# A change to a kernel

A Trainium2 kernel in Tile for eight cores. Each change is traced through the code before it is run; then its result is given, and at the end why.

## The reference

~~~python
import numpy as np
import jax
import jax.numpy as jnp
def _softmax(x, axis=-1):
    return jax.nn.softmax(x, axis=axis)
def _gelu(x):
    return jax.nn.gelu(x, approximate=True)
def _silu(x):
    return jax.nn.silu(x)
def _sigmoid(x):
    return jax.nn.sigmoid(x)
def _layernorm(x, axis=-1, eps=1e-5):
    m = jnp.mean(x, axis=axis, keepdims=True)
    v = jnp.var(x, axis=axis, keepdims=True)
    return (x - m) / jnp.sqrt(v + eps)
def _scatter_add(tgt, idx, src, axis=0):
    return tgt.at[idx].add(src)
def _segment_sum(src, seg, n):
    return jax.ops.segment_sum(src, seg, n)
kernel_name = 'mk_conv_preact_d2_conv_nhwc16_8150a6'
def setup_float32(seed: int = 0):
    np.random.seed(seed)
    _w = jnp.asarray
    def _rec_inputs():
        import jax
        import jax.numpy as jnp
        _gk = jax.random.key(0)
        x = -7.109e-05 + 0.9999 * jax.random.normal(jax.random.fold_in(_gk, 1), (64, 256, 256, 16), jnp.float32)
        return x
    x = _rec_inputs()
    def _L0_conv_setup():
        import jax, jax.numpy as jnp
        import numpy as np
        from jax import lax
        N, H, W, C = (64, 256, 256, 16)
        O, K = (16, 3)
        key = jax.random.key(0)
        k_in, k_u, k_v, k_w = jax.random.split(key, 4)
        u = jax.random.normal(k_u, (O, K), dtype=jnp.float32) * np.sqrt(2.0 / (O + K)).astype(np.float32)
        v = jax.random.normal(k_v, (O, K), dtype=jnp.float32) * np.sqrt(2.0 / (O + K)).astype(np.float32)
        w = jax.random.normal(k_w, (O, C), dtype=jnp.float32) * np.sqrt(2.0 / (O + C)).astype(np.float32)
        b = jnp.zeros((O,), dtype=jnp.float32)
        inputs = jax.random.normal(k_in, (N, H, W, C), dtype=jnp.float32)
        return {'inputs': inputs, 'u': u, 'v': v, 'w': w, 'b': b}
    _L0_conv_all = _L0_conv_setup()
    _L0_conv_in = {k: v for k, v in _L0_conv_all.items() if k in ('u', 'v', 'w', 'b', )}
    del _L0_conv_all
    def _L1_conv_setup():
        import jax, jax.numpy as jnp
        import numpy as np
        from jax import lax
        N, H, W, C = (64, 256, 256, 16)
        O, K = (16, 3)
        key = jax.random.key(0)
        k_in, k_u, k_v, k_w = jax.random.split(key, 4)
        u = jax.random.normal(k_u, (O, K), dtype=jnp.float32) * np.sqrt(2.0 / (O + K)).astype(np.float32)
        v = jax.random.normal(k_v, (O, K), dtype=jnp.float32) * np.sqrt(2.0 / (O + K)).astype(np.float32)
        w = jax.random.normal(k_w, (O, C), dtype=jnp.float32) * np.sqrt(2.0 / (O + C)).astype(np.float32)
        b = jnp.zeros((O,), dtype=jnp.float32)
        inputs = jax.random.normal(k_in, (N, H, W, C), dtype=jnp.float32)
        return {'inputs': inputs, 'u': u, 'v': v, 'w': w, 'b': b}
    _L1_conv_all = _L1_conv_setup()
    _L1_conv_in = {k: v for k, v in _L1_conv_all.items() if k in ('u', 'v', 'w', 'b', )}
    del _L1_conv_all
    return {
        "x": x,
        "L0_conv_u": _L0_conv_in["u"],
        "L0_conv_v": _L0_conv_in["v"],
        "L0_conv_w": _L0_conv_in["w"],
        "L0_conv_b": _L0_conv_in["b"],
        "L1_conv_u": _L1_conv_in["u"],
        "L1_conv_v": _L1_conv_in["v"],
        "L1_conv_w": _L1_conv_in["w"],
        "L1_conv_b": _L1_conv_in["b"],
    }
def reference_float32(x, L0_conv_u, L0_conv_v, L0_conv_w, L0_conv_b, L1_conv_u, L1_conv_v, L1_conv_w, L1_conv_b):
    import jax
    import jax.numpy as jnp
    def _L0_conv_ref(inputs, u, v, w, b):
        import jax, jax.numpy as jnp
        import numpy as np
        from jax import lax
        N, H, W, C = (64, 256, 256, 16)
        O, K = (16, 3)
        kern = jnp.einsum('lj,lk,li->ijkl', u, w, v)
        out = lax.conv_general_dilated(inputs, kern, window_strides=(1, 1), padding='SAME', dimension_numbers=('NHWC', 'HWIO', 'NHWC'))
        return jax.nn.relu(out + b)
    def _L1_conv_ref(inputs, u, v, w, b):
        import jax, jax.numpy as jnp
        import numpy as np
        from jax import lax
        N, H, W, C = (64, 256, 256, 16)
        O, K = (16, 3)
        kern = jnp.einsum('lj,lk,li->ijkl', u, w, v)
        out = lax.conv_general_dilated(inputs, kern, window_strides=(1, 1), padding='SAME', dimension_numbers=('NHWC', 'HWIO', 'NHWC'))
        return jax.nn.relu(out + b)
    def _gn(v, G=8, eps=1e-5):
        B_, H_, W_, C_ = v.shape
        g = v.reshape(B_, H_, W_, G, C_ // G)
        m = jnp.mean(g, axis=(1, 2, 4), keepdims=True)
        s = jnp.var(g, axis=(1, 2, 4), keepdims=True)
        return ((g - m) / jnp.sqrt(s + eps)).reshape(v.shape)
    def _ln_c(v, eps=1e-6):
        m = jnp.mean(v, axis=-1, keepdims=True)
        s = jnp.var(v, axis=-1, keepdims=True)
        return (v - m) / jnp.sqrt(s + eps)
    def _ln_t(v, eps=1e-5):
        m = jnp.mean(v, axis=-1, keepdims=True)
        s = jnp.var(v, axis=-1, keepdims=True)
        return (v - m) / jnp.sqrt(s + eps)
    def _to_tokens(v):
        B_, H_, W_, C_ = v.shape
        return v.reshape(B_, H_ * W_, C_)
    def _from_tokens(t, like):
        return t.reshape(like.shape)
    x = x + _L0_conv_ref(_gn(x), L0_conv_u, L0_conv_v, L0_conv_w, L0_conv_b)
    x = x + _L1_conv_ref(_gn(x), L1_conv_u, L1_conv_v, L1_conv_w, L1_conv_b)
    return x
_drawn_inputs = setup_float32
def setup_float32(seed=0):
    import zlib
    import numpy as np
    out = dict(_drawn_inputs(seed))
    spreads = {'L0_conv_b': (0.0, 0.1), 'L1_conv_b': (0.0, 0.1)}
    factors = {}
    for name, (base, spread) in spreads.items():
        noise = np.random.default_rng([zlib.crc32(name.encode()), seed]).standard_normal(out[name].shape)
        drawn = base * np.exp(spread * noise) if base else spread * noise
        out[name] = jnp.asarray(drawn.astype(out[name].dtype))
    for name, factor in factors.items():
        out[name] = (out[name] * factor).astype(out[name].dtype)
    return out
def setup_inputs():
    return {k: jnp.asarray(v).astype(jnp.bfloat16) for k, v in setup_float32(0).items()}
def reference(**inputs):
    out = reference_float32(**{k: v.astype(jnp.float32) for k, v in inputs.items()})
    return jax.tree.map(lambda v: v.astype(jnp.bfloat16), out)
~~~

## The kernel

This version passes the check below.

~~~python
from contextlib import ExitStack
import numpy as np
from concourse import mybir, bass
from concourse.libnrt import PhysicalAddress, get_dma_mask_from_physical, logical_to_physical_core_id
F32 = mybir.dt.float32
BF = mybir.dt.bfloat16
ALU = mybir.AluOpType
ACTF = mybir.ActivationFunctionType
POOL = mybir.EngineType.Pool
PERIODS = 9
GRAMS = 1
TAILS = 2
def input_shard_spec():
    return {}
def _tables():
    p = np.arange(128)
    r, wi, c = p // 64, (p // 16) % 4, p % 16
    mc = (c[:, None] == np.arange(16)[None]).astype(np.float32)
    wo = np.arange(6) - 1
    mu = np.zeros((128, 3, 6), np.float32)
    for j in range(3):
        mu[:, j, :] = (wi[:, None] - wo[None] + 1) == j
    mv = np.zeros((128, 3, 3), np.float32)
    for i in range(3):
        for ro in range(2):
            mv[:, i, ro] = (r - ro + 1) == i
        mv[:, i, 2] = np.where(r == 0, i == 2, i == 0)
    mg = ((c // 2)[:, None] == np.arange(8)[None]).astype(np.float32)
    sel = ((c // 2)[:, None] == (c // 2)[None]).astype(np.float32) / 131072
    ident = np.eye(128, dtype=np.float32)
    return np.concatenate([a.reshape(128, -1) for a in (mc, mu, mv, mg, sel, ident)], axis=1)
def kernel(tc, ins, outs):
    nc = tc.nc
    x, out = ins["x"], outs[0]
    ov = out[:].rearrange("n (p r) w c -> n p r (w c)", r=2)
    pid = nc.sync.partition_id()
    tab = _tables()
    tabd = nc.inline_tensor(tab, name="tables")
    groups = [list(range(8))]
    def image(k, r):
        if k < 4:
            return 8 * k + r
        if k < 8:
            return 31 + 7 * (k - 4) + r if r else None
        return {1: 61, 2: 62, 3: 63, 4: 60}.get(r)
    def image_index(k):
        if k < 4:
            return pid + 8 * k
        if k < 8:
            return pid + (31 + 7 * (k - 4))
        return (pid & 3) + 60
    with (
        tc.sbuf_pool(name="const", bufs=1) as const,
        tc.sbuf_pool(name="xp", bufs=1) as xp,
        tc.sbuf_pool(name="op", bufs=1) as op,
        tc.sbuf_pool(name="sm", bufs=2) as sm,
        tc.sbuf_pool(name="sm1", bufs=1) as sm1,
        tc.psum_pool(name="ptp", bufs=2) as ptp,
        tc.psum_pool(name="pcv", bufs=3) as pcv,
        ExitStack() as late,
    ):
        setup_pool = tc.sbuf_pool(name="setup", bufs=1)
        su = setup_pool.__enter__()
        nc.scalar.preload_act_table(ACTF.Sqrt)
        X = {}
        XB = [xp.tile([128, 2, 4096], BF, name=f"x{i}") for i in range(4)]
        def load(k, parts):
            X[k] = XB[k % 4]
            src = x[bass.ds(image_index(k), 1)].rearrange("n (p r) w c -> (n p) r (w c)", r=2)
            def go():
                n = 4096 // parts
                for h in range(parts):
                    nc.sync.dma_start(out=X[k][:, :, h * n : (h + 1) * n], in_=src[:, :, h * n : (h + 1) * n])
            if k < 4:
                go()
            else:
                with tc.If(pid > 0):
                    go()
        load(0, 4)
        T = su.tile([128, tab.shape[1]], F32, name="T")
        nc.scalar.dma_start(out=T[:], in_=tabd[:])
        us = su.tile([128, 2, 16, 3], BF, name="us")
        vs = su.tile([128, 2, 16, 3], BF, name="vs")
        ws = su.tile([128, 2, 16, 16], BF, name="ws")
        bs = su.tile([128, 2, 16], BF, name="bs")
        for L in range(2):
            eng = nc.sync if L else nc.scalar
            for t, nm in ((us, "u"), (vs, "v"), (ws, "w")):
                src = ins[f"L{L}_conv_{nm}"][:, :].flatten().rearrange("(o f) -> o f", o=1)
                eng.dma_start(out=t[:, L].rearrange("p a b -> p (a b)"), in_=src.broadcast_to([128, src.shape[1]]))
            src = ins[f"L{L}_conv_b"][:].rearrange("(o f) -> o f", o=1)
            eng.dma_start(out=bs[:, L], in_=src.broadcast_to([128, 16]))
        for k in range(1, 4):
            load(k, 2)
        o = 0
        mc = T[:, o : o + 16]
        o += 16
        mu = T[:, o : o + 18].rearrange("p (j w) -> p j w", j=3)
        o += 18
        mv = T[:, o : o + 9].rearrange("p (i r) -> p i r", i=3)
        o += 9
        mgt = const.tile([128, 8], F32, name="mgt")
        nc.gpsimd.tensor_copy(out=mgt[:], in_=T[:, o : o + 8])
        o += 8
        sel = const.tile([128, 128], F32, name="sel")
        nc.gpsimd.tensor_copy(out=sel[:], in_=T[:, o : o + 128])
        o += 128
        ident = const.tile([128, 128], BF, name="ident")
        nc.gpsimd.tensor_copy(out=ident[:], in_=T[:, o : o + 128])
        diag = const.tile([128, 64], BF, name="diag")
        nc.gpsimd.tensor_tensor(out=diag[:], in0=T[:, o : o + 64], in1=T[:, o + 64 : o + 128], op=ALU.add)
        ones = const.tile([128, 128], BF, name="ones")
        nc.gpsimd.memset(ones[:], 1.0 / 64)
        onesf = const.tile([128, 128], F32, name="onesf")
        nc.gpsimd.memset(onesf[:], 1.0 / 128)
        epst = const.tile([128, 1], F32, name="epst")
        nc.gpsimd.memset(epst[:], 1e-5)
        CUTS = {3: (0, 2, 4, 6), 2: (0, 4, 8), 5: (0, 2, 4, 6, 7, 8)}
        wts = {}
        for n, cuts in CUTS.items():
            wts[n] = const.tile([128, n], F32, name=f"wt{n}")
            for i in range(n):
                nc.gpsimd.memset(wts[n][:, i : i + 1], (cuts[i + 1] - cuts[i]) / 16.0)
        junk = const.tile([128, 2, 128, 2], BF, name="junk")
        XTs = [const.tile([128, 64, 132], BF, name=f"xt{i}") for i in range(2)]
        for xt in XTs:
            nc.gpsimd.memset(xt[:, :, 1:2], 0.0)
            nc.gpsimd.memset(xt[:, :, 130:131], 0.0)
        Ws, brow = [], []
        def build_weights(L):
            wm = su.tile([128, 16, 16], F32, name="wm")
            nc.gpsimd.tensor_tensor(out=wm[:], in0=ws[:, L], in1=mc.unsqueeze(1).broadcast_to([128, 16, 16]), op=ALU.mult)
            A = su.tile([128, 16], F32, name="A")
            for h in (8, 4, 2):
                nc.gpsimd.tensor_tensor(out=wm[:, :, :h], in0=wm[:, :, :h], in1=wm[:, :, h : 2 * h], op=ALU.add)
            nc.gpsimd.tensor_tensor(out=A[:], in0=wm[:, :, 0], in1=wm[:, :, 1], op=ALU.add)
            U = su.tile([128, 6, 16], F32, name="U")
            V = su.tile([128, 3, 16], F32, name="V")
            for dst, m, src, n in ((U, mu, us, 6), (V, mv, vs, 3)):
                for j in range(3):
                    a = m[:, j, :].unsqueeze(2).broadcast_to([128, n, 16])
                    b = src[:, L, :, j].unsqueeze(1).broadcast_to([128, n, 16])
                    if j == 0:
                        nc.gpsimd.tensor_tensor(out=dst[:], in0=a, in1=b, op=ALU.mult)
                    else:
                        t = su.tile([128, 6, 16], F32, name="tmpw")
                        nc.gpsimd.tensor_tensor(out=t[:, :n], in0=a, in1=b, op=ALU.mult)
                        nc.gpsimd.tensor_tensor(out=dst[:], in0=dst[:], in1=t[:, :n], op=ALU.add)
            nc.gpsimd.tensor_tensor(out=V[:], in0=V[:], in1=A[:].unsqueeze(1).broadcast_to([128, 3, 16]), op=ALU.mult)
            W = const.tile([128, 3, 6, 16], BF, name=f"W{L}")
            for rr in range(3):
                nc.gpsimd.tensor_tensor(out=W[:, rr], in0=U[:], in1=V[:, rr].unsqueeze(1).broadcast_to([128, 6, 16]), op=ALU.mult)
            br = const.tile([128, 16], BF, name=f"br{L}")
            nc.gpsimd.tensor_copy(out=br[:], in_=bs[:, L])
            Ws.append(W)
            brow.append(br)
        with tc.manual_schedule(engines={POOL}):
            build_weights(0)
            build_weights(1)
        def finish_norm(me):
            var = sm.tile([128, 1], F32, name="var")
            nc.vector.scalar_tensor_tensor(out=var[:], in0=me[:, 0:1], scalar=me[:, 0:1], in1=me[:, 1:2], op0=ALU.mult, op1=ALU.subtract)
            nc.vector.tensor_scalar(out=var[:], in0=var[:], scalar1=-1.0, scalar2=0.0, op0=ALU.mult, op1=ALU.max)
            sd = sm.tile([128, 1], F32, name="sd")
            nc.scalar.activation(out=sd[:], in_=var[:], func=ACTF.Sqrt, bias=epst[:])
            return sd
        def finish_norm2(me, sd, pool=sm, tag=""):
            rs = pool.tile([128, 1], F32, name="rs" + tag)
            nc.vector.reciprocal(out=rs[:], in_=sd[:])
            nb = pool.tile([128, 1], F32, name="nb" + tag)
            nc.vector.scalar_tensor_tensor(out=nb[:], in0=me[:, 0:1], scalar=-1.0, in1=rs[:], op0=ALU.mult, op1=ALU.mult)
            return rs, nb
        def transposes(k, i, tp=None):
            tp = ptp.tile([128, 8, 128], BF, name="tp")[:] if tp is None else tp
            for b in range(8):
                for r in range(2):
                    nc.tensor.transpose(out=tp[64 * r : 64 * r + 64, b], in_=X[k][:, r, (8 * i + b) * 64 : (8 * i + b + 1) * 64], identity=ident[:])
            return tp
        def raw_transposes(k, wide):
            return [transposes(k, 0), transposes(k, 1), transposes(k, 2, wide[:, 0]), transposes(k, 3, wide[:, 1])]
        class Gram:
            def __init__(self, k, ps, col=0, banks=(0, 1)):
                self.x, self.k = X[k], k
                self.half = [ps[64 * r : 64 * r + 64, banks[r], col : col + 65] for r in range(2)]
            def mm(self, lo, hi, start=False):
                for b in range(lo, hi):
                    cols = [self.x[:, r, b * 64 : (b + 1) * 64] for r in range(2)]
                    for r in range(2):
                        nc.tensor.matmul(self.half[r][:, 0:64], lhsT=cols[r], rhs=cols[r], start=start and b == lo, stop=b == 63, skip_group_check=True)
                    for r in range(2):
                        nc.tensor.matmul(self.half[r][:, 64:65], lhsT=cols[r], rhs=ones[:, 0:1], start=False, stop=b == 63, skip_group_check=True)
            def extract(self, sums):
                prod = sm1.tile([128, 64], F32, name="prod")
                for r in range(2):
                    h = slice(64 * r, 64 * r + 64)
                    nc.vector.tensor_scalar(out=sums[h, 0:1], in0=self.half[r][:, 64:65], scalar1=64.0, scalar2=None, op0=ALU.mult)
                    nc.vector.scalar_tensor_tensor(
                        out=prod[h], in0=self.half[r][:, 0:64], scalar=1.0, in1=diag[h], op0=ALU.mult, op1=ALU.mult,
                        accum_out=sums[h, 1:2],
                    )
            def finish(self, mep):
                me = sm.tile([128, 2], F32, name="me")
                nc.vector.tensor_copy(out=me[:], in_=mep)
                self.rs, self.nb = finish_norm2(me, finish_norm(me), sm1, "g" + str(self.k))
        def spread(sums, mep):
            nc.tensor.matmul(mep, lhsT=sel[:], rhs=sums, start=True, stop=True)
        sums = sm1.tile([128, 4], F32, name="sums")
        gps = pcv.tile([128, 2, 512], F32, name="gram", tag="cps")
        gram0 = Gram(0, gps)
        gram0.mm(0, 64, start=True)
        raw0 = [transposes(0, i) for i in range(2)]
        gram0.extract(sums)
        mep = pcv.tile([128, 2], F32, name="mep", tag="cps")
        spread(sums[:, :2], mep[:])
        gram0.finish(mep[:])
        setup_pool.__exit__(None, None, None)
        slp = late.enter_context(tc.sbuf_pool(name="sl", bufs=1, reuse_waits="tile"))
        SLOTS = [[slp.tile([128, 2048], BF, name=f"slot{i}_{r}") for r in range(1, 8)] for i in range(3)]
        OCS = [op.tile([128, 2048], BF, name=f"oc{i}") for i in range(4)]
        class Stats:
            def __init__(self, L, k, parts, nact):
                self.gram, self.L = None, L
                self.xt, self.cuts, self.P, self.nact, self.n = X[k], CUTS[parts], parts, nact, 8 - nact
                own, tag = (sm, "1") if L else (sm1, f"0{k % 3}")
                self.bn = own.tile([128, 8, parts, 6], F32, name="bn" + tag)
                self.st = own.tile([128, 2, 8, 2 * parts], F32, name="st" + tag)
                if nact:
                    nc.vector.memset(self.st[:, :, self.n :], 0.0)
            def src(self, g, part):
                v = self.xt[:].rearrange("p r (w c) -> p r w c", c=16)
                return v[:, :, 32 * self.cuts[part] : 32 * self.cuts[part + 1], 2 * g : 2 * g + 2]
            def dve(self, part):
                return [lambda g=g: nc.vector.bn_stats(out=self.bn[:, g, part, :], in_=self.src(g, part)) for g in range(self.n)]
            def act(self, part):
                w = 32 * (self.cuts[part + 1] - self.cuts[part])
                def one(g, f, i):
                    nc.scalar.activation(
                        out=junk[:, :, :w], in_=self.src(g, part), func=f, scale=(1.0 / 1024, 1.0 / 32)[i],
                        accum_out=self.st[:, i, g, part : part + 1],
                    )
                return [lambda g=g, i=i, f=f: one(g, f, i) for g in range(self.n, 8) for i, f in enumerate((ACTF.Identity, ACTF.Square))]
            def p1(self):
                n, P = self.n, self.P
                t = self.bn[:, :n].rearrange("p g h (e s) -> p g h e s", s=3)
                m2 = self.bn[:, :n].rearrange("p g h (e s) -> p (g h e) s", s=3)[:, :, 2]
                s0 = self.st[:, 0, :n].rearrange("p g (h e) -> p g h e", e=2)
                s1 = self.st[:, 1, :n].rearrange("p g k -> p (g k)")
                nc.vector.tensor_tensor(out=s0, in0=t[:, :, :, :, 1], in1=wts[P][:].unsqueeze(1).unsqueeze(3).broadcast_to([128, n, P, 2]), op=ALU.mult)
                sq = sm1.tile([128, 80], F32, name="sq")
                sqv = sq[:, : n * 2 * P]
                nc.vector.tensor_tensor(out=sqv.rearrange("p (g h e) -> p g h e", g=n, h=P), in0=t[:, :, :, :, 1], in1=s0, op=ALU.mult)
                nc.vector.scalar_tensor_tensor(out=s1, in0=m2, scalar=1.0 / 1024, in1=sqv, op0=ALU.mult, op1=ALU.add)
            def mm(self, at=None):
                w = 32 * self.P
                if at is not None:
                    self.ps = at
                else:
                    self.ps = ptp.tile([128, 160], F32, name="pstat", tag="tp")[:]
                nc.tensor.matmul(self.ps[:, :w], lhsT=onesf[:], rhs=self.st[:].rearrange("p a g b -> p (a g b)"), start=True, stop=True)
            def p2a(self):
                w = 32 * self.P
                pr = sm1.tile([128, 160], F32, name="pr")
                v = lambda t: t[:, :w].rearrange("p (a g b) -> p a g b", a=2, g=8)
                msk = mgt[:].unsqueeze(1).unsqueeze(3).broadcast_to([128, 2, 8, 2 * self.P])
                nc.vector.tensor_tensor(out=v(pr), in0=v(self.ps), in1=msk, op=ALU.mult)
                self.me = sm.tile([128, 2], F32, name="me")
                nc.vector.tensor_reduce(out=self.me[:], in_=pr[:, :w].rearrange("p (a x) -> p a x", a=2), op=ALU.add, axis=mybir.AxisListType.X)
            def p2b(self):
                if self.gram:
                    nc.vector.tensor_tensor(out=self.me[:], in0=self.me[:], in1=self.more, op=ALU.add)
                self.sd = finish_norm(self.me)
            def p2(self):
                self.p2a()
                self.p2b()
            def p3(self):
                self.rs, self.nb = finish_norm2(self.me, self.sd, sm, str(self.L))
        ST = {}
        def evacuate(L, k, i, tp, on_dve=False):
            s = ST[L, k]
            if on_dve:
                nc.vector.tensor_scalar(out=XTs[L][:, 8 * i : 8 * i + 8, 2:130], in0=tp, scalar1=s.rs[:], scalar2=s.nb[:], op0=ALU.mult, op1=ALU.add)
                return
            nc.scalar.activation(out=XTs[L][:, 8 * i : 8 * i + 8, 2:130], in_=tp, func=ACTF.Identity, scale=s.rs[:], bias=s.nb[:])
        def blocks(g):
            for bi in range(-1, 9):
                b = 8 * g + bi
                if 0 <= b < 64:
                    a, z = max(-1, -4 * bi), min(4, 31 - 4 * bi)
                    yield b, (4 * bi + a) * 16, (4 * bi + z + 1) * 16, a + 1, z + 2
        def conv_halves(L, g, ps):
            W, XT = Ws[L], XTs[L]
            br = brow[L][:].unsqueeze(1).broadcast_to([128, 32, 16])
            nc.tensor.matmul(ps[:, 0], lhsT=ones[64:128, :], rhs=br[64:128], start=True, stop=False, skip_group_check=True)
            nc.tensor.matmul(ps[:, 1], lhsT=ones[0:64, :], rhs=br[0:64], start=True, stop=False, skip_group_check=True)
            for b, c0, c1, a, z in blocks(g):
                nc.tensor.matmul(ps[:, 0, c0:c1], lhsT=XT[64:128, b, 1:129], rhs=W[64:128, 2, a:z].rearrange("p a b -> p (a b)"), start=False, stop=False, skip_group_check=True)
                nc.tensor.matmul(ps[:, 1, c0:c1], lhsT=XT[0:64, b, 3:131], rhs=W[0:64, 2, a:z].rearrange("p a b -> p (a b)"), start=False, stop=False, skip_group_check=True)
        def conv_main(L, g, ps):
            W, XT = Ws[L], XTs[L]
            jobs = list(blocks(g))
            for n, (b, c0, c1, a, z) in enumerate(jobs):
                for ro in range(2):
                    nc.tensor.matmul(ps[:, ro, c0:c1], lhsT=XT[:, b, 2:130], rhs=W[:, ro, a:z].rearrange("p a b -> p (a b)"), start=False, stop=n == len(jobs) - 1, skip_group_check=True)
        def finish_layer(L, k, g, ps, oc):
            sl = slice(g * 512, (g + 1) * 512)
            if L == 0:
                o = X[k][:, :, sl]
            elif k < 2 and g < 2:
                o = oc[:, g % 2 * 1024 : g % 2 * 1024 + 1024].rearrange("p (r c) -> p r c", r=2)
            else:
                o = oc[:].rearrange("p (r c) -> p r c", r=2)[:, :, (g % 2) * 512 : (g % 2 + 1) * 512]
            nc.vector.scalar_tensor_tensor(out=o, in0=ps[:], scalar=0.0, in1=X[k][:, :, sl], op0=ALU.max, op1=ALU.add)
        turn = [0]
        def gather(k, c, n, oc):
            senders = [r for r in range(1, 8) if image(k, r) is not None]
            parts = [(1, 2), (4, 5), (6, 3), (7,)] if turn[0] == 0 else [(1, 2), (3, 4, 5, 6, 7)]
            parts = [[r for r in p if r in senders] for p in parts]
            slots = SLOTS[turn[0] % 3]
            turn[0] += 1
            with tc.collective(replica_groups=groups, sems=len(parts), shared_outs=[s[:] for s in slots], stream=f"s{turn[0] % 2}", alternate_barrier_sems=True) as cc:
                for arm in tc.SwitchCoreId([POOL]):
                    rank = arm.logical % 8
                    base = arm.logical - rank
                    phys = [logical_to_physical_core_id(base + r, arm.node_id_4, trn_type="TRN2") for r in range(8)]
                    me = arm.pa.phys
                    if rank in senders:
                        pa = PhysicalAddress.from_phys(phys[0], node_id=arm.node_id_4)
                        cc.remote_dma(
                            slots[rank - 1][:, : 2 * n],
                            oc,
                            remote_sem=cc.sems[[rank in p for p in parts].index(True)],
                            pid=pa.pnc,
                            routing_id=pa.rid,
                            dma_engine_mask=get_dma_mask_from_physical(me, phys[0]),
                        )
                    else:
                        cc.wait_entry_barrier(synchronizes=[s[:] for s in slots])
                        if rank == 0:
                            for sem, p in zip(cc.sems, parts):
                                if p:
                                    tot = sum(bin(get_dma_mask_from_physical(phys[r], me)).count("1") for r in p)
                                    cc.wait_inc(sem, tot, acquire=[slots[r - 1][:] for r in p])
            def store(r, src):
                nc.sync.dma_start(out=ov[image(k, r), :, :, c : c + n], in_=src.rearrange("p (r c) -> p r c", r=2))
            with tc.If(pid == 0):
                if image(k, 0) is not None:
                    store(0, oc)
                for r in sum(parts, []):
                    store(r, slots[r - 1][:, : 2 * n])
        def slots():
            A = [(0, k, g) for k in range(PERIODS) for g in range(8)]
            B = [(1, k, g) for k in range(PERIODS) for g in range(8)]
            seq = [(a, None) for a in A[:8]]
            lead = [0, 2, 2, 3] + [5] * (PERIODS - 4)
            for k in range(GRAMS):
                seq += [(None, None)] * 2 + [(None, b) for b in B[8 * k : 8 * k + 4]]
                seq += list(zip(A[8 * k + 8 : 8 * k + 12], B[8 * k + 4 : 8 * k + 8]))
                seq += [(a, None) for a in A[8 * k + 12 : 8 * k + 16]]
            lead = [0, 2, 3, 4] + [5] * (PERIODS - 4)
            i, j = 8 * GRAMS + 8, 8 * GRAMS
            while i < len(A) or j < len(B):
                a = A[i] if i < len(A) else None
                k = j // 8
                b = B[j] if j < len(B) and (i >= 8 * (k + 1) + lead[k] or not a) else None
                if k in (1, 2, 3) and b and j % 8 < (0, 3, 2, 2)[k]:
                    a = None
                seq.append((a, b))
                i += a is not None
                j += b is not None
            return seq
        LA = 2
        seq = slots()
        where = {j: t for t, pair in enumerate(seq) for j in pair if j}
        early = {j: max(0, t - LA) for j, t in where.items()}
        for k in range(1, GRAMS + 1):
            early[0, k, 0] = where[0, k, 0] - 1
        for L, k, g in sorted(where):
            if g:
                early[L, k, g] = max(0, min(early[L, k, g], where[L, k, g - 1] - 1))
        pend = {"dve": [], "act": []}
        credit = {"dve": 0.0, "act": 0.0}
        def push(L, k, part):
            s = ST[L, k]
            d = early[L, k, 0]
            n = s.cuts[part + 1] - s.cuts[part]
            pend["dve"].extend((d, 0.07 + 0.1335 * n, f) for f in s.dve(part))
            pend["act"].extend((d, 0.13 + 0.13 * n, f) for f in s.act(part))
        def take(e, t, time):
            p = pend[e]
            p.sort(key=lambda x: x[0])
            credit[e] = min(credit[e], 0.5) + time
            while p and (credit[e] > 0.2 or p[0][0] <= t):
                credit[e] -= p[0][1]
                p.pop(0)[2]()
        def new_stats0(k):
            if GRAMS < k < PERIODS:
                ST[0, k] = Stats(0, k, 2, 4 if k > 5 else 3)
                for part in range(2):
                    push(0, k, part)
        def prepare(js):
            tps = [transposes(j[1], j[2]) for j in js]
            for j, tp in zip(js, tps):
                evacuate(*j, tp)
        order = {mybir.EngineType.PE, mybir.EngineType.DVE, mybir.EngineType.Activation}
        with tc.manual_schedule(engines=order):
            psums, oc, done_early = {}, {}, set()
            ST[0, 0] = gram0
            for i in range(2):
                evacuate(0, 0, i, raw0[i], 1 - i)
            for t, pair in enumerate(seq):
                now = [j for j in pair if j]
                nxt = sorted(j for j, at in early.items() if at == t and j[:2] + (min(j[2], 2),) not in ((0, 0, 0), (0, 0, 1)))
                nxt = [j for j in nxt if j not in done_early]
                starts = [j for j in nxt if j[2] == 0 and j != (0, 0, 0)]
                if not now:
                    credit["dve"] = credit["act"] = 0.0
                for j in starts:
                    take("dve", t, 0)
                    take("act", t, 0)
                    if j[0] == 1 and j[1] >= TAILS:
                        ST[j[:2]].p1()
                ahead = [ST[0, k] for k in range(GRAMS + 1, PERIODS) if early[0, k, 0] == t + 1]
                if ahead:
                    take("dve", t + 1, 0)
                    take("act", t + 1, 0)
                    ahead[0].p1()
                prepare([j for j in nxt if j not in starts])
                for L, k, g in now:
                    psums[L] = pcv.tile([128, 2, 512], F32, name="cps")
                    conv_halves(L, g, psums[L])
                if starts and not now:
                    nx2 = [j[:2] + (i,) for j in starts for i in range(1, 4)]
                    wide = pcv.tile([128, 2, 8, 128], BF, name="wide", tag="cps")
                    tail = pcv.tile([128, 2, 512], F32, name="tail", tag="cps")
                    ST[starts[0][:2]].gram = Gram(starts[0][1], tail, 0, (0, 0))
                    s = ST[starts[0][:2]]
                    raw = list(zip(starts + nx2, raw_transposes(starts[0][1], wide)))
                    done_early.update(nx2)
                    s.gram.mm(48, 56, start=True)
                    aside = pcv.tile([128, 2, 512], F32, name="aside", tag="cps")
                    s.mm(at=aside[:, 1])
                    s.gram.mm(56, 64)
                    s.gram.extract(sums[:, :2])
                    s.p2a()
                    s.more = tail[:, 1, 0:2]
                    spread(sums[:, :2], s.more)
                    nk = starts[0][1] + 1
                    ST[0, nk] = Gram(nk, aside, 0, (0, 0))
                    ST[0, nk].mm(0, 24, start=True)
                    s.p2b()
                    s.p3()
                    for j, tp in raw:
                        evacuate(*j, tp, 1 - j[2] % 2)
                tailed = [j for j in starts if now and j[0] == 1 and j[1] < TAILS]
                if now:
                    for j in tailed:
                        tail = ptp.tile([128, 512], F32, name="tail", tag="tp")
                        s = ST[j[:2]]
                        s.gram = Gram(j[1], tail[:].unsqueeze(1), 0, (0, 0))
                        s.gram.mm(48, 64, start=True)
                        s.mm(at=tail[:, 128:])
                        s.gram.extract(sums[:, :2])
                        s.p2a()
                    for j in starts:
                        if j[0] == 0 or j in tailed:
                            continue
                        ST[j[:2]].mm()
                        take("dve", t, 0.6)
                        ST[j[:2]].p2()
                        take("dve", t, 0.6)
                        ST[j[:2]].p3()
                    prepare([j for j in starts if j not in tailed])
                for L, k, g in now:
                    conv_main(L, g, psums[L])
                for s in ahead:
                    s.mm()
                    s.p2a()
                for j in tailed:
                    s = ST[j[:2]]
                    s.more = s.ps[:, 160:162]
                    spread(sums[:, :2], s.more)
                    s.p2b()
                    s.p3()
                    prepare([j])
                if now in [[(1, k, 1)] for k in range(GRAMS)]:
                    ST[0, now[0][1] + 1].mm(24, 64)
                if now in [[(1, k, 2)] for k in range(GRAMS)]:
                    mep = ptp.tile([128, 2], F32, name="mep", tag="tp")
                    spread(sums[:, :2], mep[:])
                take("dve", t, 0 if not now or now in ([(1, 0, 0)], [(1, 0, 1)]) else 2.1 - 1.2 * len(starts) if len(now) == 2 else 1.3)
                take("act", t, 0 if not now else 1.9 if len(now) == 2 else 0.95)
                if now in [[(0, k, 7)] for k in range(TAILS)]:
                    k = now[0][1]
                    take("dve", early[1, k, 0], 0)
                    take("act", early[1, k, 0], 0)
                    ST[1, k].p1()
                for L, k, g in now:
                    if L == 1 and g % 2 == 0:
                        oc["t"] = OCS[(4 * k + g // 2) % 4]
                    finish_layer(L, k, g, psums[L], oc.get("t"))
                    if L == 0:
                        parts = 3 if k < TAILS else 5 if k <= 3 else 2
                        if (1, k) not in ST:
                            ST[1, k] = Stats(1, k, parts, 2 if k <= 3 else 1)
                        if g + 1 in CUTS[parts]:
                            push(1, k, CUTS[parts].index(g + 1) - 1)
                        if g == (3 if k + 2 in (5, 6) else 7):
                            new_stats0(k + 2)
                    else:
                        if k < 2 and g < 2:
                            gather(k, g * 512, 512, oc["t"][:, g % 2 * 1024 : g % 2 * 1024 + 1024])
                        elif g % 2 == 1:
                            gather(k, g // 2 * 1024, 1024, oc["t"][:])
                        if g == 7 and k + 4 < PERIODS:
                            load(k + 4, 2)
                        if k < GRAMS and g == 1:
                            ST[0, k + 1].extract(sums[:, :2])
                        if k < GRAMS and g == 2:
                            ST[0, k + 1].finish(mep[:])
                for s in ahead:
                    s.p2b()
                    s.p3()
~~~

## The check

Each version is built for the chip and then run in the instruction-level simulator with its race detector on. The run must end, and the outputs must be finite and agree with the reference within bounds. A version can fail by a data race, a semaphore race, a deadlock, NaN or inf, wrong values, a read of memory that it has not written, or a refusal by the build. The simulator fills memory that was never written with NaN and refuses most reads of bytes that still belong to an earlier tile. Tile gives a tile its slot at its first write; tiles of one tag take their slots in the order in which the code first writes them, while other ready work may be reordered; a deadlock over slots is found when the kernel is built.

## Change 1, to the kernel above

~~~diff
--- before.py
+++ after.py
@@ -356,7 +356,7 @@
                 seq += [(None, None)] * 2 + [(None, b) for b in B[8 * k : 8 * k + 4]]
                 seq += list(zip(A[8 * k + 8 : 8 * k + 12], B[8 * k + 4 : 8 * k + 8]))
                 seq += [(a, None) for a in A[8 * k + 12 : 8 * k + 16]]
-            lead = [0, 2, 3, 4] + [5] * (PERIODS - 4)
+            lead = [0, 1, 3, 4] + [5] * (PERIODS - 4)
             i, j = 8 * GRAMS + 8, 8 * GRAMS
             while i < len(A) or j < len(B):
                 a = A[i] if i < len(A) else None
@@ -374,6 +374,7 @@
         early = {j: max(0, t - LA) for j, t in where.items()}
         for k in range(1, GRAMS + 1):
             early[0, k, 0] = where[0, k, 0] - 1
+        early[1, 1, 0] = early[1, 1, 1] = where[1, 1, 0] - 1
         for L, k, g in sorted(where):
             if g:
                 early[L, k, g] = max(0, min(early[L, k, g], where[L, k, g - 1] - 1))
@@ -424,7 +425,8 @@
                     take("dve", t + 1, 0)
                     take("act", t + 1, 0)
                     ahead[0].p1()
-                prepare([j for j in nxt if j not in starts])
+                held = [j for j in nxt if j not in starts and (j[0], j[1], 0) in starts]
+                prepare([j for j in nxt if j not in starts and j not in held])
                 for L, k, g in now:
                     psums[L] = pcv.tile([128, 2, 512], F32, name="cps")
                     conv_halves(L, g, psums[L])
@@ -481,7 +483,7 @@
                     spread(sums[:, :2], s.more)
                     s.p2b()
                     s.p3()
-                    prepare([j])
+                    prepare([j] + held)
                 if now in [[(1, k, 1)] for k in range(GRAMS)]:
                     ST[0, now[0][1] + 1].mm(24, 64)
                 if now in [[(1, k, 2)] for k in range(GRAMS)]:
~~~

### Trace

1. The hunks.
 - `lead[1]` goes from 2 to 1. This changes `seq`, hence `where` and `early`.
 - A new line sets `early[1,1,0]` and `early[1,1,1]` to `where[1,1,0] - 1`. It decides when `XTs[1]` blocks 0..15 are filled.
 - `held` takes every non-start job of `nxt` whose own start is in `starts`, and leaves these out of the first `prepare`. It touches tag `tp` and `XTs`.
 - `prepare([j] + held)` stands inside `for j in tailed:`. It takes two `tp` tiles in place of one.

2. The schedule by hand. t0..7 are (0,0,0..7); t8 and t9 are empty; t10..13 are (1,0,0..3). t14..17 pair (0,1,0..3) with (1,0,4..7), and t18..21 are (0,1,4..7). The loop starts at t22 with i=16, j=8. Its test `i >= 8 * (k + 1) + lead[k]` now needs 17, so t22 is (0,2,0) alone. t23..25 are (1,1,0..2) alone, since `j % 8 < 3` clears `a`. t26..30 pair (0,2,1..5) with (1,1,3..7). t31..35 are A[22..26], and (1,2,0) stands at t36, where the old lead also puts it.

3. Are image 1's layer 1 inputs in time? Both early entries become 22, and the minimum for g=1 keeps 22. `finish_layer` of (0,1,7) is issued at t21. `p1` also runs at t21, after `take("dve", early[1, k, 0], 0)` drains everything due by 22. At t22 the gram reads X[1] columns 48..63 after that write. `conv_halves` of (1,1,0) at t23 needs `XTs[1]` groups 0 and 1, both issued at t22 by `prepare([j] + held)`; group 2 has early 23. This place is in order.

4. Do two `tp` tiles beside `tail` block? `ptp` has two slots. `tail` holds one, (1,1,0) takes the other, and (1,1,1) needs the slot of `tail`. The last reads of `tail` are the `p2b` add of `self.more` and the earlier `p2a`. They are issued before `prepare` and depend on no later PE instruction. The transposes wait and then proceed, so no cycle forms.

5. Does moving (0,2,1) to t26 harm `XTs[0]`? early[0,2,1] = min(24, 21) = 21 and early[0,2,2] = min(25, 25) = 25. The conv of (0,2,0) at t22 finds group 1, and that of (0,2,1) at t26 finds group 2. The overwritten blocks 8..15 were last read by conv (0,1,2) at t16. Closed.

6. Does `held` catch any other job? For most starts, early[g=0] = where-2 and early[g=1] is at least where-1, so they differ. The old line `early[0, k, 0] = where[0, k, 0] - 1` makes an exception for k=1: early[0,1,0] = 14-1 = 13. Then early[0,1,1] = min(15-2, 14-1) = 13 as well. At t=0 the jobs (0,0,0) and (0,0,1) are filtered out of `nxt`, so nothing is held there.

7. What happens to (0,1,1) at t13? `done_early` holds only (1,0,1..3), added at t8, so (0,1,1) stays in `nxt`. `now` is [(1,0,3)] and `starts` is [(0,1,0)], hence `held` = [(0,1,1)]. The first `prepare` skips it. `tailed` asks for `j[0] == 1` and is empty, so `prepare([j] + held)` never runs. The other call, `prepare([j for j in starts if j not in tailed])`, covers only (0,1,0). At t14 `held` is built anew and `nxt` matches early 14 only. The job (0,1,1) is therefore never prepared.

8. The consequence. `XTs[0][:, 8:16]` still holds image k=0, put there by `evacuate(0, 0, 1, ...)` before the loop. Convs (0,1,0), (0,1,1) and (0,1,2), at t14..16, read those blocks. The bytes are written, finite and in the same live tile, so neither NaN nor an uninitialised read arises. No instruction is left waiting, since Tile derives its waits from the accesses that exist. The layer 0 result for w 32..63 of each core's second image comes from another image's pixels, along with the neighbouring columns at w 31 and 64. It then enters the residual and the group statistics of layer 1.

9. Weighing. Pool order, slot release and the new schedule hold. The dropped evacuation is certain on every schedule. An eighth of the width of eight images gets unrelated conv terms of ordinary size, far beyond bf16 rounding. The forecast is finite wrong values.

Verdict before the run: it gives wrong values (chance of passing: 3 in 100).

### Result

The version gave wrong values.

~~~text
AssertionError: relative error 3.341087e-02 > 2e-2
assert 0.03341086930962357 < 0.02
~~~

## Trying a fix

Step 7 found this fault: at t13 `held` takes (0,1,1), while `tailed` is empty. The message's relative error 3.341087e-02 against 2e-2 is the finite error from its missing evacuation. One repair is to hold only jobs whose start is in `tailed`, where they are prepared.

~~~diff
--- before.py
+++ after.py
@@ -426,5 +426,5 @@
                     take("act", t + 1, 0)
                     ahead[0].p1()
-                held = [j for j in nxt if j not in starts and (j[0], j[1], 0) in starts]
+                held = [j for j in nxt if j not in starts and now and j[0] == 1 and j[1] < TAILS and (j[0], j[1], 0) in starts]
                 prepare([j for j in nxt if j not in starts and j not in held])
                 for L, k, g in now:
~~~

At t13 (0,1,1) returns to the first `prepare`, where the passing kernel had it; the scales of `ST[0, 1]` were issued at t12. At t22 (1,1,1) is still held until `p3`, since `tailed` contains (1,1,0) alone, so it is prepared once. The remaining risk is a hidden fault of the new t22 order, with two `tp` tiles after `tail`; its last reads come before them, so this weighs little. Chance of passing: 92 in 100.

The patched version passed the check.

The run confirms that the patch closes the fault; the patched version was not run on a chip. It is a cure: (0,1,1) is evacuated again at t13, and (1,1,1) is still held at t22, so nothing of the change is given up. The fault could also be mended by preparing the held jobs whose start is not in `tailed` before `conv_halves`.

## Why change 1 failed

A job that `held` takes out of the first `prepare` must still be prepared once, before the convs that read its blocks. Here the exception `early[0, k, 0] = where[0, k, 0] - 1` lets a layer 0 start and its second group fall in one trip, while the only later call for held jobs stands under a layer 1 condition. Before the change the unfiltered `prepare([j for j in nxt if j not in starts])` protected the job.

A chip would be harmed too, because the instructions are absent from the program (not run).

The trace in hindsight. The forecast was right and reached by the real cause. Steps 6 and 7 decided it.

One slip: step 3 says the gram reads "X[1] columns 48..63". `mm(48, 64)` covers blocks 48..63, which are columns 3072..4095. Its conclusion stands.

The patched version keeps the new `lead`, the early entries and `prepare([j] + held)`, and it passed, which agrees with step 4 that the two `tp` tiles beside `tail` do not block. No step rested on left-out lines.

To carry over. When a change takes jobs out of a common list to issue them later, run the filter over every trip and confirm that each job it catches reaches the later call, which here stood inside a loop over a narrower set.
